# A change to a kernel

A Trainium2 kernel in raw Bass. Each change is traced through the code before it is run; then its result is given, and at the end why.

## The inputs

From the reference program:

~~~python
kernel_name = 'mk_seq_postln_d1_jaxref_r4_b59cee'
_drawn_inputs = setup_inputs
def setup_inputs(seed: int=0):
    np.random.seed(seed)
    _w = jnp.asarray
    def _L0_attn_setup():
        import jax, jax.numpy as jnp
        import numpy as np
        IN_FEATURES = 512
        HEAD_NUM = 64
        D = IN_FEATURES // HEAD_NUM
        SCALE = float(np.sqrt(D))
        key = jax.random.key(seed)
        ks = jax.random.split(key, 9)
        F = IN_FEATURES
        x = jax.random.normal(ks[0], (4, 256, F), dtype=jnp.float32)
        w = lambda k: jax.random.normal(k, (F, F), dtype=jnp.float32) * 0.02
        b = lambda k: jax.random.normal(k, (F,), dtype=jnp.float32) * 0.01
        return {'x': x, 'Wq': w(ks[1]), 'bq': b(ks[2]), 'Wk': w(ks[3]), 'bk': b(ks[4]), 'Wv': w(ks[5]), 'bv': b(ks[6]), 'Wo': w(ks[7]), 'bo': b(ks[8])}
    _L0_attn_in = _L0_attn_setup()
    def _L0_ffn_setup():
        import jax, jax.numpy as jnp
        import numpy as np
        TOPK = 6
        CAP = 256
        ROUTE_SCALE = 1.0
        key = jax.random.key(seed)
        k = jax.random.split(key, 6)
        B, T, C = (2, 512, 512)
        E, H, HS = (64, 64, 128)
        std = 0.01
        return {'x': jax.random.normal(k[0], (B, T, C), jnp.float32), 'w_gate': jax.random.normal(k[1], (C, E), jnp.float32) * std, 'w_shared_up': jax.random.normal(k[2], (C, 2 * HS), jnp.float32) * std, 'w_shared_down': jax.random.normal(k[3], (HS, C), jnp.float32) * std, 'w_up': jax.random.normal(k[4], (E, C, 2 * H), jnp.float32) * std, 'w_down': jax.random.normal(k[5], (E, H, C), jnp.float32) * std}
    _L0_ffn_in = _L0_ffn_setup()
    _d = {'L0_attn_x': _L0_attn_in['x'], 'L0_attn_Wq': _L0_attn_in['Wq'], 'L0_attn_bq': _L0_attn_in['bq'], 'L0_attn_Wk': _L0_attn_in['Wk'], 'L0_attn_bk': _L0_attn_in['bk'], 'L0_attn_Wv': _L0_attn_in['Wv'], 'L0_attn_bv': _L0_attn_in['bv'], 'L0_attn_Wo': _L0_attn_in['Wo'], 'L0_attn_bo': _L0_attn_in['bo'], 'L0_ffn_w_gate': _L0_ffn_in['w_gate'], 'L0_ffn_w_shared_up': _L0_ffn_in['w_shared_up'], 'L0_ffn_w_shared_down': _L0_ffn_in['w_shared_down'], 'L0_ffn_w_up': _L0_ffn_in['w_up'], 'L0_ffn_w_down': _L0_ffn_in['w_down']}
    _x0 = _d['L0_attn_x']
    _d['L0_attn_x'] = jax.random.normal(jax.random.fold_in(jax.random.key(seed), 1), (1, 2048, 512), dtype=_x0.dtype)
    del _x0
    return _d
def setup_inputs(seed=0):
    import zlib
    import numpy as np
    out = dict(_drawn_inputs(seed))
    spreads = {}
    factors = {'L0_attn_Wq': 8.0,
     'L0_attn_bq': 8.0,
     'L0_attn_Wk': 8.0,
     'L0_attn_bk': 8.0,
     'L0_attn_Wv': 7.693,
     'L0_attn_bv': 8.0,
     'L0_attn_Wo': 6.288,
     'L0_attn_bo': 5.907,
     'L0_ffn_w_gate': 8.0,
     'L0_ffn_w_shared_up': 8.0,
     'L0_ffn_w_shared_down': 8.0,
     'L0_ffn_w_up': 8.0,
     'L0_ffn_w_down': 8.0}
    for name, (base, spread) in spreads.items():
        noise = np.random.default_rng([zlib.crc32(name.encode()), seed]).standard_normal(out[name].shape)
        drawn = base * np.exp(spread * noise) if base else spread * noise
        out[name] = jnp.asarray(drawn.astype(out[name].dtype))
    for name, factor in factors.items():
        out[name] = (out[name] * factor).astype(out[name].dtype)
    return out
~~~

## The kernel

This version passes the check below. Parts that the changes do not touch are left out, as marked.

~~~python
from contextlib import ExitStack
import numpy as np
import concourse.bass as bass
from concourse import mybir
F32 = mybir.dt.float32
F32R = mybir.dt.float32r
BF16 = mybir.dt.bfloat16
U32 = mybir.dt.uint32
ALU = mybir.AluOpType
ACT = mybir.ActivationFunctionType
AX = mybir.AxisListType
P = 128
BANK = 512
# ... lines 14 to 24 left out
def build(nc, x, x_t, Wq, bq, Wk, bk, Wv, bv, Wo, bo, w_gate, w_sup, w_sdown, w_up, w_down, out):
    _, T, C = x.shape
    D = 64
    H = C // D
    SCALE = float(np.sqrt(8.0))
    E = w_gate.shape[2]
# ... lines 31 to 33 left out
    TOPK, CAP, EPS = 6, 256, 1e-5
    NT = T // P
    QC = 256
    QT = QC // P
    NCH = T // QC
# ... lines 39 to 41 left out
    WITH = C + TOPK
# ... lines 43 to 45 left out
    with ctx:
        def sb(name, shape, dt=F32, stack=ctx):
            return stack.enter_context(nc.sbuf_tensor(name, shape, dt))
        def sem(name):
            return ctx.enter_context(nc.semaphore(name))
        def hbm(name, shape, dt=F32):
            return nc.dram_tensor(name, shape, dt).ap()
        q_hbm = hbm("q_hbm", (H // 2, 2, P, T))
        x1_hbm = hbm("x1_hbm", (T, C))
# ... lines 55 to 60 stand in the diff
        ident = sb("ident", [P, P])
        code_row = sb("code_row", [P, NT, TOPK])
        zeros = sb("zeros", [P, ZW])
        weight_of = sb("weight_of", [P, NT, TOPK])
        half_neg = sb("half_neg", [P, 1])
        code_of = sb("code_of", [P, E], U32)
        att = ExitStack()
# ... lines 68 to 72 left out
        k_stack = sb("k_stack", [P, H, T], F32R, att)
        early = ExitStack()
        w_raw = [None] + [sb(f"w_raw{i}", [P, KC, C], F32, early) for i in (1, 2)]
        raw_k = ExitStack()
        w_raw[0] = sb("w_raw0", [P, KC, C], F32, raw_k)
# ... lines 78 to 80 left out
        q_hi.append(sb("q_hi1", [P, 2 * BANK], F32R, early))
# ... lines 82 to 87 left out
        bo_all = sb("bo_all", [P, C], F32, att)
        before = sb("before", [P, P], BF16, att)
        ones_bf = sb("ones_bf", [P, P], BF16, att)
        iota_e = sb("iota_e", [P, E], F32, att)
        count_so_far = sb("count_so_far", [P, E], BF16, att)
        row_min = sb("row_min", [P, 2, QT, 2], F32, att)
        row_sum = sb("row_sum", [P, 2, QT, 2], F32, att)
        row_inv = sb("row_inv", [P, QT], F32, att)
# ... lines 96 to 98 left out
        w_hi[0], w_lo[0] = (sb(name, [P, KC, C], F32R, pro) for name in ("w_hi0", "w_lo0"))
        v_rows = ExitStack()
        v_gap = sb("v_gap", [P, 2, C], F32, v_rows)
        v_plain = [sb(f"v_plain{i}", [P, 2, C], F32, v_rows) for i in range(2)]
        v_rows.close()
        w_hi[1], w_lo[1] = (sb(name, [P, KC, C], F32R, pro) for name in ("w_hi1", "w_lo1"))
        bias_k = sb("bias_k", [P, KC], F32, pro)
        bias_q = sb("bias_q", [P, KC], F32, pro)
        pro.close()
        prob = sb("prob", [P, 2, QT, T], F32, att)
# ... lines 109 to 114 stand in the diff
        resid = [sb(f"resid{i}", [P, WITH], F32, att) for i in range(QT)]
        x1_t = sb("x1_t", [P, KC, P], F32, att)
        moments = sb("moments", [P, 18], F32, att)
        stats = (moments[:, 0:6], moments[:, 6:12])
        mean_var, rstd = (moments[:, 12:14], moments[:, 14:16]), (moments[:, 16:17], moments[:, 17:18])
        class Routing:
            def __init__(self, name):
                small = sb(f"small{name}", [P, 1 + 4 * TOPK], F32, att)
# ... lines 123 to 125 left out
                self.score = sb(f"score{name}", [P, E], F32, att)
                self.top = sb(f"top{name}", [P, 8], F32, att)
                self.top_i = sb(f"top_i{name}", [P, 8], U32, att)
                self.picked = sb(f"picked{name}", [P, E], BF16, att)
            def over_turned(self, x1_t):
                self.x1_t = x1_t
                self.onehot = x1_t[:, 0:TOPK * E // P, :].rearrange("p a b -> p (a b)").rearrange(
                    "p (k e) -> p k e", e=E)
# ... lines 134 to 160 left out
        y_out = [sb(f"y_out{i}", [P, 2, C], F32, moe) for i in range(NY)]
        up_hi = [sb(f"up_hi{i}", [P, KC, 2 * HE], F32R, moe) for i in range(NU)]
        up_lo = [sb(f"up_lo{i}", [P, KC, 2 * HE], F32R, moe) for i in range(NU)]
        row_at = sb("row_at", [P, 2 * E], U32, moe)
        hit = [sb(f"hit{i}", [P, 2, 2, TOPK], U32, moe) for i in range(2)]
        NP, ND = 13 + DEFER, 6
        rows_hi.append(sb("rows_hi2", [P, KC, CAP], F32R, moe))
        rows_lo.append(sb("rows_lo2", [P, KC, CAP], F32R, moe))
        up_pairs += [sb(f"up_pair{i}", [P, 2, KC, 2 * HE], F32, moe) for i in range(NB // 2, 11)]
        down_w += [sb(f"down_w{i}", [2 * HE, C], F32, moe) for i in range(NB // 2, ND)]
        up_pairs += [sb(f"up_pair{i}", [P, 2, KC, 2 * HE], F32, moe) for i in range(11, 13)]
        moe.close()
        rows_hi.append(rows_behind[0])
        rows_lo.append(rows_behind[1])
        LATE_ROWS = (0, 1, 3)
        NG, BY_PE = 7, 3
        got = [sb(f"got{i}", [P, TOPK, C]) for i in range(NG)]
        f_stats = hid[0][:, 0:12].rearrange("p (t n) -> p t n", t=2)
        f_mv = hid[0][:, 12:12 + 2 * NT].rearrange("p (t n) -> p t n", n=2)
        f_rstd, f_shift = (hid[0][:, 44 + i * NT:44 + (i + 1) * NT] for i in range(2))
        g_const, g_lo, g_vlo, g_join, g_bias, g_root, g_count = (sem(f"pool_{n}") for n in (
# ... lines 182 to 192 stand in the diff
            "x_lo", "w_lo", "k_lo", "q_lo", "v_add", "v_lo"))
        v_min, v_lo, v_sum, v_inv, v_scaled = (sem(f"dve_{n}") for n in ("min", "p_lo", "sum", "inverse", "scaled"))
        v_resid, v_norm = sem("dve_resid"), sem("dve_norm")
        v_meas, v_route = [sem(f"dve_measure{j}") for j in range(2)], [sem(f"dve_route{j}") for j in range(2)]
        v_suplo, v_rlo, v_gate, v_hid, v_base = (sem(f"dve_{n}") for n in (
            "sup_lo", "rows_lo", "gate", "hid", "base"))
        v_acc, v_fin, a_out = sem("dve_acc"), sem("dve_final"), sem("act_out")
        a_diag, p_comb, v_rowat, v_code = sem("act_diag"), sem("pe_combined"), sem("dve_row_at"), sem("dve_code")
        d_x = [sem(f"dma_x{i}") for i in range(KC + 3)]
        d_w = [sem(f"dma_w{i}") for i in range(KC + 2)]
        d_bias, d_bv, d_once, d_wo, d_zero, d_sup = (sem(f"dma_{n}") for n in (
# ... lines 204 to 209 stand in the diff
        NI = SH + E
        for d in range(DEFER):
            unused = base[:, 2 * (SH - 1 + d):2 * (SH + d), :].rearrange("p t n -> p (t n)")
            up_pairs.append(unused.rearrange("p (g k h) -> p g k h", g=2, k=KC))
        d_r, d_up = [sem(f"dma_rows{b}") for b in range(NB)], [sem(f"dma_up{b}") for b in range(NP)]
        d_down = [sem(f"dma_down{b}") for b in range(ND)]
        d_yzero, d_fill = sem("dma_y_zero"), sem("dma_zero_block")
        d_y = [sem(f"dma_y{b}") for b in range(NY)]
        d_got = [sem(f"dma_got{i}") for i in range(NG)]
        d_last = [sem(f"dma_got_last{i}") for i in range(3)]
        d_o, v_last = sem("dma_out"), sem("dve_last")
        STEPS, LAG = 4, 6
        LAST = NCH * H * STEPS
        NS = NT // 2
# ... lines 224 to 250 left out
        def wait_bank(e, take, bank):
# ... lines 252 to 264 left out
            elif kind == "turn" and n % 2:
                e.wait_ge(a_copy, n // 2 + 1)
# ... lines 267 to 272 left out
            elif n < SH or n >= NI:
                e.wait_ge(v_base, n + 1 if n < SH else n - E + 1)
# ... lines 275 to 310 left out
        y_pieces = y_hbm.rearrange("(g p t) n -> g p (t n)", p=P, t=2)
        NZ, Z_EARLY = T * TOPK // (2 * P), 39
# ... lines 313 to 315 left out
        def prologue_over(e):
            e.wait_ge(p_v, NS)
            e.wait_ge(v_vlo, NS)
            e.wait_ge(g_vlo, NS)
            e.wait_ge(a_vhi, 2 * NS)
# ... lines 321 to 327 left out
        def attention_over(e):
            e.wait_ge(p_scores, LAST)
            e.wait_ge(p_pv, LAST)
        def head_out(e, m):
            if m % 2:
                e.wait_ge(d_feats, 16 * (m // 2 + 1))
            else:
                e.wait_ge(g_join, m + 1)
        def keys_under_rows(n):
            return (2 * (n + 1) * WITH - 1) // T
        def head_used(e, h):
            e.wait_ge(p_scores, (END * H + h) * STEPS + STEPS)
# ... lines 340 to 369 left out
        def load_rows(e, n):
# ... lines 371 to 376 left out
            elif n >= SH:
                rows_free(e, b, n - SH)
                if n < SH + NB:
                    for j in range(2):
                        e.wait_ge(d_scat[j], 16 * TOPK * NCH)
                e.dma_start(rows[b][:, :, :], disp_rows[n - SH]).then_inc(d_r[b], 16)
            else:
                head_used(e, keys_under_rows(n))
                e.wait_ge(d_st, 16 * (NT - 4))
                e.dma_start(rows[b][:, :, 0:C], x1_rows[n]).then_inc(d_r[b], 16)
        def up_w(g):
            return up_pairs[g // 2 % NP][:, g % 2, :, :]
        def load_up(e, pair):
# ... lines 390 to 394 left out
            elif pair >= NB // 2:
# ... lines 396 to 398 left out
                if 11 <= pair < 13:
                    e.wait_ge(p_proj, 2 * NCH)
# ... lines 401 to 404 left out
                if pair == 12:
                    for j in range(2):
                        e.wait_ge(v_route[j], K_ROUTE * NCH)
# ... lines 408 to 421 left out
        LAST_TILE, BESIDE, PIECES = NT - 1, NT - 4, 3
# ... lines 423 to 439 left out
        def sync(e):
# ... lines 441 to 455 left out
            e.dma_start(bv_all, bv.partition_broadcast(P)).then_inc(d_bv, 16)
            load_w(KC + 1)
            e.dma_start(wg_sb[:, :, :], w_gate[:, :, :]).then_inc(d_once, 16)
            e.dma_start(bo_all[:, :], bo.partition_broadcast(P)).then_inc(d_once, 16)
            e.wait_ge(g_const, 5)
            def zero_disp(pieces):
                for g in pieces:
                    e.dma_start(disp_pieces[g], zero_hbm).then_inc(d_zero, 16)
# ... lines 464 to 475 left out
            def load_q(m):
                c, h = divmod(m, H)
                if m >= 2:
                    e.wait_ge(p_scores, 4 * (m - 2) + 4)
# ... lines 480 to 488 left out
            def store_x1(t, j):
                e.wait_ge(v_norm, t + 1)
                e.dma_start(x1_hbm[t * P:(t + 1) * P, :], resid[j][:, 0:C]).then_inc(
# ... lines 492 to 499 left out
            def load_resid(c, j):
                if c == END:
                    head_used(e, keys_under_rows(NS - 1))
                elif c:
                    e.wait_ge(d_scat[j], 16 * TOPK * c)
                    e.wait_ge(d_st, 16 * 2 * c)
                e.dma_start(rows_of_chunk(c, j), x_tiles[c * QT + j]).then_inc(d_resid[j], 16)
            def load_for_shared(s):
# ... lines 508 to 510 left out
                elif s == 23:
                    for j in range(QT):
                        load_resid(END, j)
                elif s == 24:
                    head_used(e, 4)
                    e.dma_start(sup_w[:, :, :], w_sup[:, :, :]).then_inc(d_sup, 16)
                    e.dma_start(sdown_w[:, :], w_sdown).then_inc(d_sup, 16)
# ... lines 518 to 525 stand in the diff
                mv, uv = divmod(s - LAG - 1, STEPS)
                if mv >= 0 and uv == STEPS - 1:
                    e.wait_ge(v_scaled, mv + 1)
                    e.dma_start(moved[0:D, :], scaled[D:P, :]).then_inc(d_moved, 16)
                    if mv % H == H - 1 and mv // H < END:
                        jobs.append(chunk_end(mv // H))
                mj, uj = divmod(s - LAG - 2, STEPS)
                if mj >= 0 and uj == STEPS - 1 and mj % 2:
                    e.wait_ge(g_join, mj + 1)
                    e.dma_start(feats[D:P, (mj % H) // 2, :], moved[0:D, :]).then_inc(d_feats, 16)
                if s >= 30 and (s - 30) % 32 == 0 and (s - 30) // 32 < END:
                    load_resid((s - 30) // 32, 0)
                if s >= 40 and (s - 40) % 32 == 0:
                    load_resid((s - 40) // 32, 1)
                load_for_shared(s - END * H * STEPS)
# ... lines 541 to 550 stand in the diff
            for pair in range(NB // 2, NP):
                if pair != 12:
                    load_up(e, pair)
            for pair in range(NB // 2, ND):
                load_down(e, pair)
# ... lines 556 to 560 left out
            for n in range(SH - 2, NI):
# ... lines 562 to 564 left out
                for pair in range(ups, min(E // 2, (n + 2 * NP - SH + 4) // 2)):
# ... lines 566 to 568 left out
                if (n - SH) % 2 == 0 and ND <= pair < E // 2:
# ... lines 570 to 572 left out
            e.wait_ge(d_yzero, 16 * NZ)
            for b in range(NY):
                e.wait_ge(d_y[b], 32 * (E // NY))
# ... lines 576 to 587 left out
        def gpsimd(e):
            e.memset(ident[:, :], 0.0).then_inc(g_const, 1)
# ... lines 590 to 603 left out
            for g in range(NS):
                e.wait_ge(a_vhi, 2 * g + 2)
                src = v_plain[g % 2][:, 0, :].rearrange("p (h c) -> p h c", h=H)
                e.tensor_tensor(v_pair[:, 2 * g, :, D:P], src, v_pair[:, 2 * g, :, 0:D].bitcast(F32),
                                ALU.subtract).then_inc(g_vlo, 1)
# ... lines 609 to 620 left out
            def scatter(c, j, k):
                if k == 0:
                    e.wait_ge(v_code, 2 * c + j + 1)
                e.indirect_dma_start(
                    disp_hbm, bass.IndirectOffsetOnAxis(scat[j][:, k:k + 1], 0), sent_of_chunk(c, j), None,
                    bounds_check=E * CAP - 1, oob_is_err=False).then_inc(d_scat[j], 16)
            def chunk_end(c):
# ... lines 628 to 636 left out
                if c == 0:
                    e.wait_ge(d_zero, 16 * E)
# ... lines 639 to 667 left out
            for s in range(LAST + LAG + 2):
                r = s - LAG
                if 0 <= r < LAST and r % 2:
                    m, u = divmod(r, STEPS)
                    e.wait_ge(a_copy, r // 2 + 1)
                    e.tensor_tensor(p_lo[1][:, 2:4, :], prob[:, m % 2, :, (4 * u + 2) * P:(4 * u + 4) * P],
                                    p_hi[1][:, 2:4, :].bitcast(F32), ALU.subtract).then_inc(g_lo, 1)
                side_step(jobs)
                mv, uv = divmod(s - LAG - 1, STEPS)
# ... lines 677 to 685 left out
                if mj >= 0 and uj == STEPS - 1:
                    e.wait_ge(v_scaled, mj + 1)
# ... lines 688 to 696 left out
            for n in range(-LEAD, NI + 1):
# ... lines 698 to 706 left out
                for i in outputs_at(n):
                    if i == SH:
                        e.wait_ge(d_yzero, 16 * NZ)
# ... lines 710 to 718 left out
            for n, part in enumerate(FINAL):
# ... lines 720 to 728 left out
                e.tensor_tensor(f_shift[:, tiles], f_shift[:, tiles], f_rstd[:, tiles], ALU.mult).then_inc(g_froot, 1)
        def scalar(e):
            def split_weights(i):
# ... lines 732 to 735 left out
                e.activation(w_hi[m % 2][:, ks, :], w_raw[m][:, ks, :], ACT.Copy).then_inc(a_whi, 1)
            def split_x(i):
                g, ks = x_piece(i)
                e.wait_ge(d_x[i], 16)
                e.activation(x_hi[:, 4 * g:4 * g + 4, ks, :].rearrange("p t k q -> p k t q"),
                             x_raw[g][:, ks, :].rearrange("p k (t q) -> p k t q", t=4), ACT.Copy).then_inc(a_xhi, 1)
# ... lines 742 to 768 left out
            for g in range(NS):
# ... lines 770 to 773 left out
                for t in range(2):
                    e.activation(v_pair[:, 2 * g + t, :, 0:D],
                                 v_plain[g % 2][:, t, :].rearrange("p (h c) -> p h c", h=H),
                                 ACT.Copy).then_inc(a_vhi, 1)
            constants_in(e)
            def flip_x1(c, j):
# ... lines 780 to 784 left out
                e.activation(routing_of(c, j).x1_t[:, :, :], bank_of(c, j)[:, :].rearrange("p (k q) -> p k q", k=KC),
                             ACT.Copy).then_inc(a_x1t, 1)
# ... lines 787 to 811 left out
            for s in range(LAST + LAG + 2):
                r = s - LAG
                m, u = divmod(r, STEPS)
                if 0 <= r < LAST:
                    view = slot_of_take("turn", r)[:, :].rearrange("p (t q) -> p t q", t=4)
                    b = u % 2
                    if r >= 2:
                        e.wait_ge(p_pv, r - 1)
                    for half in range(2):
                        two = slice(2 * half, 2 * half + 2)
                        e.wait_ge(p_turned, 2 * r + half + 1)
                        e.activation(p_hi[b][:, two, :], view[:, two, :], ACT.Copy).then_inc(a_phi, 1)
                    if u % 2:
                        e.activation(prob[:, m % 2, :, (4 * u + 2) * P:(4 * u + 4) * P], view[:, 2:4, :],
                                     ACT.Copy).then_inc(a_copy, 1)
                side_step(jobs)
                mv, uv = divmod(s - LAG - 1, STEPS)
                if mv >= 0 and uv == STEPS - 1 and mv % H == H - 1 and mv // H < END:
                    jobs.append(chunk_end(mv // H))
                if s == LAST + 4:
                    e.wait_ge(d_sup, 32)
                    head_used(e, H - 1)
                    e.activation(sup_hi[:, :, :], sup_w[:, :, :], ACT.Copy).then_inc(a_suphi, 1)
                if 3 <= s < LAST + 3:
                    me, ue = divmod(s - 3, STEPS)
                    half, j = divmod(ue, QT)
                    e.wait_ge(v_min, 4 * me + 2 + j + 1)
                    keys = prob[:, me % 2, j, half * HALF:(half + 1) * HALF]
# ... lines 840 to 850 stand in the diff
                for f in flips_at(n):
                    e.wait_ge(p_flip, f + 1)
                    if f >= LEAD:
                        e.wait_ge(p_up, f - LEAD + 1)
                    e.activation(rows_hi[f % LEAD][:, :, :],
                                 slot_of_take("flip", f)[:, :].rearrange("p (k q) -> p k q", k=KC),
                                 ACT.Copy).then_inc(a_rhi, 1)
                for g in split_at(n):
# ... lines 859 to 861 left out
                    e.activation(up_hi[g % NU][:, :, :], up_w(g), ACT.Copy).then_inc(a_uphi, 1)
# ... lines 863 to 875 left out
                for i in outputs_at(n):
                    e.wait_ge(p_down, y_pair(i))
                    y_free(e, i)
                    e.activation(y_out[i % NY][:, :, :],
                                 slot_of_take("down", i)[:, :].rearrange("p (t n) -> p t n", t=2),
                                 ACT.Copy).then_inc(a_y, 1)
                side_step(jobs)
            for d in range(DEFER):
                e.wait_ge(p_flip, NI + d + 1)
                e.wait_ge(p_up, NI)
                e.activation(rows_hi[LATE_ROWS[d]][:, :, :],
                             slot_of_take("flip", NI + d)[:, :].rearrange("p (k q) -> p k q", k=KC),
                             ACT.Copy).then_inc(a_rhi, 1)
# ... lines 889 to 893 left out
            def make_diag(u):
                if u >= 2:
                    e.wait_ge(p_comb, u - 1)
                for i, k in enumerate(by_pe(u)):
                    e.activation(diag(u, i), ident[:, :], ACT.Copy, scale=weight_of[:, u, k:k + 1]).then_inc(a_diag, 1)
# ... lines 899 to 926 left out
        def vector(e):
# ... lines 928 to 966 left out
            def add_v(g):
                e.wait_ge(p_v, g + 1)
                if g >= 2:
                    e.wait_ge(v_vlo, g - 1)
                    e.wait_ge(g_vlo, g - 1)
                e.tensor_tensor(v_plain[g % 2][:, :, :],
                                slot_of_take("v", g)[:, :].rearrange("p (t n) -> p t n", t=2),
                                bv_all.unsqueeze(1).to_broadcast([P, 2, C]), ALU.add).then_inc(v_vadd, 1)
            def low_v(g):
                e.wait_ge(a_vhi, 2 * g + 2)
                e.tensor_tensor(v_pair[:, 2 * g + 1, :, D:P],
                                v_plain[g % 2][:, 1, :].rearrange("p (h c) -> p h c", h=H),
                                v_pair[:, 2 * g + 1, :, 0:D].bitcast(F32), ALU.subtract).then_inc(v_vlo, 1)
# ... lines 980 to 996 left out
            def normalize(c, j):
                e.wait_ge(g_root, 2 * c + j + 1)
                to = rows_of_chunk(c, j)
                e.tensor_scalar(to, to, mean_var[j][:, 0:1], rstd[j][:, 0:1],
                                ALU.subtract, ALU.mult).then_inc(v_norm, 1)
# ... lines 1002 to 1015 left out
            def mark(c, j):
# ... lines 1017 to 1019 left out
                e.tensor_tensor(
                    own.onehot[:, :, :], iota_e[:, :].unsqueeze(1).to_broadcast([P, TOPK, E]),
                    own.top_f[:, :].unsqueeze(2).to_broadcast([P, TOPK, E]), ALU.is_equal).then_inc(done, 1)
# ... lines 1023 to 1029 left out
            def write_codes(c, j):
                e.scalar_tensor_tensor(
                    out=sent_of_chunk(c, j)[:, C:WITH].bitcast(U32), in0=routing_of(c, j).top_f[:, :],
                    scalar=float(CODE_E), in1=code_row[:, 2 * c + j, :], op0=ALU.mult, op1=ALU.add).then_inc(v_code, 1)
            def pick_rank(c, j):
                own, done = routing_of(c, j), v_route[j]
                e.wait_ge(p_rank, 2 * c + j + 1)
                e.tensor_tensor(own.onehot[:, :, :], own.onehot[:, :, :],
                                bank_of(c, j)[:, 0:E].unsqueeze(1).to_broadcast([P, TOPK, E]),
                                ALU.mult).then_inc(done, 1)
# ... lines 1040 to 1043 left out
            def find_slots(c, j):
                own, done, at = routing_of(c, j), v_route[j], K_ROUTE * c
                e.wait_ge(done, at + 9)
                e.tensor_scalar(own.over[:, :], own.place[:, :], float(CAP), float(SKIP), ALU.is_ge,
                                ALU.mult).then_inc(done, 1)
                e.scalar_tensor_tensor(out=own.slot_f[:, :], in0=own.top_f[:, :], scalar=float(CAP),
                                       in1=own.place[:, :], op0=ALU.mult, op1=ALU.add).then_inc(done, 1)
# ... lines 1051 to 1058 left out
            def share(c, j):
                own, done, at = routing_of(c, j), v_route[j], K_ROUTE * c
                e.wait_ge(done, at + 14)
                e.tensor_scalar(own.top[:, 0:TOPK], own.top[:, 0:TOPK], own.top_sum[:, 0:1], None,
                                ALU.mult).then_inc(done, 1)
            def keep_weights(c, j):
                own = routing_of(c, j)
                e.wait_ge(v_route[j], K_ROUTE * c + 15)
                e.scalar_tensor_tensor(out=weight_of[:, 2 * c + j, :], in0=own.place[:, :], scalar=float(CAP),
                                       in1=own.top[:, 0:TOPK], op0=ALU.is_lt, op1=ALU.mult).then_inc(v_route[j], 1)
# ... lines 1069 to 1116 left out
            for s in range(LAST + LAG + 2):
                side_step(jobs)
                r = s - LAG
                m, u = divmod(r, STEPS)
                if 0 <= r < LAST:
                    b = u % 2
                    view = slot_of_take("turn", r)[:, :].rearrange("p (t q) -> p t q", t=4)
                    for half in range(2 - u % 2):
                        two = slice(2 * half, 2 * half + 2)
                        e.wait_ge(a_phi, 2 * r + half + 1)
                        e.tensor_tensor(p_lo[b][:, two, :], view[:, two, :], p_hi[b][:, two, :].bitcast(F32),
# ... lines 1128 to 1138 stand in the diff
                    e.wait_ge(a_suphi, 1)
                    e.tensor_tensor(sup_lo[:, :, :], sup_w[:, :, :], sup_hi[:, :, :].bitcast(F32),
                                    ALU.subtract).then_inc(v_suplo, 1)
                if s < LAST:
                    ms, us = divmod(s, STEPS)
                    half, j = divmod(us, QT)
                    e.wait_ge(p_scores, s + 1)
                    if ms >= 2:
                        e.wait_ge(p_turned, 2 * ((ms - 2) * 4 + 2 * half + 1) + 2)
# ... lines 1148 to 1150 left out
                    first = row_min[:, ms % 2, j, 0:1] if half else 3.0e38
                    e.tensor_scalar(
                        prob[:, ms % 2, j, half * HALF:(half + 1) * HALF], slot_of_take("scores", s)[:, :],
                        -1.0 / SCALE, first, ALU.mult, ALU.min,
                        accum_out=row_min[:, ms % 2, j, half:half + 1]).then_inc(v_min, 1)
                if s < V_LATE:
                    low_v(NS - V_LATE - 1 + s)
                    add_v(NS - V_LATE + s)
                elif s == V_LATE + 1:
# ... lines 1160 to 1165 stand in the diff
                    e.reciprocal(row_inv[:, :], row_inv[:, :]).then_inc(v_inv, 1)
                side_step(jobs)
            def add_base(n):
                group = group_of(n)
                e.wait_ge(p_down, n + 1)
                e.tensor_tensor(base[:, 2 * group:2 * group + 2, :],
                                slot_of_take("down", n)[:, :].rearrange("p (t n) -> p t n", t=2),
                                rows[rows_of_item(n)][:, :, 0:C], ALU.add).then_inc(v_base, 1)
            attention_over(e)
            jobs = [last_end(END)]
            for n in range(-LEAD, NI + 1):
                for f in flips_at(n):
# ... lines 1178 to 1184 left out
                    e.tensor_tensor(hit[pair % 2][:, :, :, :], rows_all[:, b:b + 2, :, C:WITH].bitcast(U32),
# ... lines 1186 to 1193 left out
                if 0 <= i < NI:
# ... lines 1195 to 1198 left out
                    if i < SH:
                        e.scalar_tensor_tensor(out=gate_g[o][0:width, :], in0=gate_e[o][0:width, :], scalar=1.0,
                                               in1=gate, op0=ALU.add, op1=ALU.mult).then_inc(v_gate, 1)
                        e.wait_ge(v_gate, i + 1)
                        e.scalar_tensor_tensor(out=target, in0=gate_g[o][0:width, :], scalar=0.5, in1=value,
                                               op0=ALU.mult, op1=ALU.mult).then_inc(v_hid, 1)
                    else:
                        e.tensor_tensor(target, gate_e[o][0:width, :], value, ALU.mult).then_inc(v_hid, 1)
# ... lines 1207 to 1221 left out
            for i in range(NI, NI + DEFER):
# ... lines 1223 to 1225 left out
                e.tensor_tensor(target, gate_e[i % 2][0:width, :], value, ALU.mult).then_inc(v_hid, 1)
            for i in range(NI, NI + DEFER):
                add_base(i)
            e.wait_ge(v_base, NS)
# ... lines 1230 to 1244 left out
            for n, part in enumerate(FINAL):
# ... lines 1246 to 1259 left out
                if LAST_TILE in part:
                    e.wait_ge(g_froot, 2 * n + 1)
                    e.tensor_scalar(base[:, LAST_TILE, :], base[:, LAST_TILE, :], f_mv[:, LAST_TILE, 0:1],
                                    f_rstd[:, LAST_TILE:LAST_TILE + 1], ALU.subtract, ALU.mult).then_inc(v_last, 1)
                else:
                    e.tensor_scalar(f_shift[:, tiles], f_mv[:, tiles, 0], -1.0, None, ALU.mult).then_inc(v_fin, 1)
        def tensor(e):
            def three_products(dst, weights, moving, done=None, first=lambda k: None):
                for k in range(KC):
                    first(k)
                    for n, (a, b) in enumerate(((0, 0), (0, 1), (1, 0))):
                        made = e.matmul(dst, weights[a](k), moving[b](k), start=(k, n) == (0, 0),
                                        stop=(k, n) == (KC - 1, 2))
                if done is not None:
                    made.then_inc(done, 1)
# ... lines 1275 to 1308 left out
            misc_read, late_read = [], [(v_scaled, NCH * H)]
            def reads_of(c, j):
                return late_read if c == END and j else misc_read
            def wait_misc(reads=misc_read):
                if reads:
                    e.wait_ge(*reads[-1])
            def out_project(c, j):
# ... lines 1316 to 1319 left out
                for k in range(KC):
                    made = e.matmul(bank_of(c, j)[:, :], feats[:, k, j * P:(j + 1) * P], wo_sb[:, k, :],
                                    start=k == 0, stop=k == KC - 1)
                made.then_inc(p_proj, 1)
                reads_of(c, j).append((v_resid, 2 * c + j + 1))
            def turn_x1(c, j):
                e.wait_ge(v_norm, 2 * c + j + 1)
                wait_misc(reads_of(c, j))
                for k in range(KC):
                    made = e.transpose(bank_of(c, j)[:, k * P:(k + 1) * P], rows_of_chunk(c, j)[:, k * P:(k + 1) * P],
                                       ident[:, :])
                made.then_inc(p_x1t, 1)
                reads_of(c, j).append((a_x1t, 2 * c + j + 1))
            def gate_scores(c, j):
                wait_misc(reads_of(c, j))
                for k in range(KC):
                    made = e.matmul(bank_of(c, j)[:, 0:E], routing_of(c, j).x1_t[:, k, :], wg_sb[:, k, :],
                                    start=k == 0, stop=k == KC - 1)
                made.then_inc(p_gate, 1)
                reads_of(c, j).append((a_score, 2 * c + j + 1))
            def rank(c, j):
# ... lines 1341 to 1345 left out
                e.matmul(bank[:, 0:E], ones_bf[:, :], count_so_far[:, :], start=False, stop=True).then_inc(p_rank, 1)
# ... lines 1347 to 1377 left out
            for s in range(LAST + LAG + 2):
                r = s - LAG
                m, u = divmod(r, STEPS)
                if 0 <= r < LAST:
# ... lines 1382 to 1384 left out
                    e.wait_ge(a_exp, 4 * m + 2 * (u // 2) + 2)
                    for t in range(4):
                        for j in range(QT):
                            made = e.transpose(view[:, t, j * P:(j + 1) * P],
                                               prob[:, m % 2, j, (4 * u + t) * P:(4 * u + t + 1) * P], ident[:, :])
                        if t % 2:
                            made.then_inc(p_turned, 1)
                if s < LAST:
# ... lines 1393 to 1396 left out
                    for n in range(2):
                        wait_bank(e, ("scores", s), n)
                        keys = slice(half * HALF + n * BANK, half * HALF + (n + 1) * BANK)
                        for part in range(2):
                            made = e.matmul(slot[:, n * BANK:(n + 1) * BANK], qs[:, part, j * P:(j + 1) * P],
                                            k_stack[:, ms % H, keys], start=part == 0, stop=part == 1)
                    made.then_inc(p_scores, 1)
# ... lines 1404 to 1407 left out
                mv, uv = divmod(rv, STEPS)
                if rv >= 0 and rv < LAST:
                    b = uv % 2
                    if rv == 0:
                        e.wait_ge(a_vhi, 2 * NS)
                        e.wait_ge(v_vlo, NS)
                        e.wait_ge(g_vlo, NS)
                    if uv == 0 and mv:
                        e.wait_ge(v_scaled, mv)
                    for t in range(4):
                        if t % 2 == 0:
                            e.wait_ge(a_phi, 2 * rv + t // 2 + 1)
# ... lines 1420 to 1424 left out
                        for part, src in enumerate((p_hi[b], p_lo[b])):
                            made = e.matmul(pv_acc[:, 0:QC], v_pair[:, kt, mv % H, :], src[:, t, :],
                                            start=kt == 0 and part == 0, stop=kt == NT - 1 and part == 1)
                    made.then_inc(p_pv, 1)
# ... lines 1429 to 1442 stand in the diff
                    e.wait_ge(v_norm, NT)
                else:
                    rows_in(e, f)
                wait_bank(e, ("flip", f), 0)
                wait_bank(e, ("flip", f), 1)
                for k in range(KC):
                    for t in range(2):
                        made = e.transpose(view[:, k, t, :], rows[rows_of_item(f)][:, t, k * P:(k + 1) * P], ident[:, :])
                made.then_inc(p_flip, 1)
# ... lines 1452 to 1463 left out
            def expert_up(i):
# ... lines 1465 to 1467 left out
                else:
                    wait_misc((late_read, misc_read)[(i - SH) % 2])
# ... lines 1470 to 1473 left out
            def shared_down(n):
# ... lines 1475 to 1478 left out
                for t in range(2):
                    made = e.matmul(slot[:, t * BANK:(t + 1) * BANK], hid[n % 2][:, t * P:(t + 1) * P],
                                    sdown_w[:, :], start=True, stop=True)
                made.then_inc(p_down, 1)
            def expert_down(items):
# ... lines 1484 to 1489 left out
                for t in range(2):
                    for i in items:
                        at = slice((i - SH) % 2 * HE, ((i - SH) % 2 + 1) * HE)
                        made = e.matmul(slot_of_take("down", i)[:, t * BANK:(t + 1) * BANK],
                                        hid[pair % 2][at, t * P:(t + 1) * P], down_w[pair % ND][at, :],
                                        start=True, stop=True)
                        if t:
                            made.then_inc(p_down, 1)
# ... lines 1498 to 1520 left out
            e.wait_ge(v_base, NS)
            e.wait_ge(a_y, E)
            for u in range(NT):
                if u >= 6:
                    e.wait_ge(v_acc, acc_before(u - 6) + 1)
                if u < BESIDE:
                    e.matmul(comb(u), ident[:, :], base[:, u, :], start=True, stop=False)
                for i, k in enumerate(by_pe(u)):
                    got_in(e, u, k)
                    e.wait_ge(a_diag, diag_before(u) + i + 1)
                    made = e.matmul(comb(u), diag(u, i), got[u % NG][:, k, :], start=i == 0 and u >= BESIDE,
                                    stop=k == by_pe(u)[-1])
                made.then_inc(p_comb, 1)
# ... lines 1534 to 1540 left out
        "L0_attn_Wo", "L0_attn_bo", "L0_ffn_w_gate", "L0_ffn_w_shared_up", "L0_ffn_w_shared_down",
        "L0_ffn_w_up", "L0_ffn_w_down"]
_BLOCKED = ["L0_attn_Wq", "L0_attn_Wk", "L0_attn_Wv", "L0_attn_Wo", "L0_ffn_w_gate", "L0_ffn_w_shared_up",
            "L0_ffn_w_up"]
_OUTS = [((1, 2048, 512), "float32")]
# ... lines 1546 to 1552 stand in the diff
    def pass_in(name, a):
        a = np.ascontiguousarray(a)
        arrays[name] = a
        args.append(nc.dram_tensor(name, a.shape, mybir.dt.from_np(a.dtype), kind="ExternalInput").ap())
    for name in _INS:
# ... lines 1558 to 1560 left out
        elif name in _BLOCKED:
# ... lines 1562 to 1567 left out
    for i, (shape, dtype) in enumerate(_OUTS):
        dt = mybir.dt.from_np(np.dtype(dtype))
        args.append(nc.dram_tensor(f"out_{i}", shape, dt, kind="ExternalOutput").ap())
# ... lines 1571 to 1573 left out
~~~

## The check

Each version is built for the chip and then run in the instruction-level simulator with its race detector on. The run must end, and the outputs must be finite and agree with the reference within bounds. A version can fail by a data race, a semaphore race, a deadlock, NaN or inf, wrong values, a read of memory that it has not written, or a refusal by the build. The simulator fills memory that was never written with NaN and refuses most reads of bytes that still belong to an earlier tile. The race detector takes semaphore waits and drains, with what follows from them, as order. Queue order serves between TensorE's matmuls and transposes, except in the row-tile case below; on another engine it does not order a compute instruction's write after an earlier compute instruction's read, whatever the distance. It also counts as data races, when nothing orders them, two engines on one PSUM bank and 32-partition quadrant, reads included; two matmuls from different row tiles of one tiling mode into one bank and quadrant; and two Pool instructions in which different Q7 cores both read or both write the same 16 partitions, the cores being counted from each operand's start partition. A wait on an engine's compute instruction covers its earlier compute instructions. Most reads of SBUF or PSUM bytes last written under another tensor's name are refused, padding included.

## Change 1, to the kernel above

~~~diff
--- before.py
+++ after.py
@@ -55,6 +55,7 @@
         disp_hbm = hbm("disp_hbm", (E * CAP, WITH))
         y_hbm = hbm("y_hbm", (T * TOPK, C))
         zero_hbm = hbm("zero_hbm", (P, 2 * WITH))
+        inv_hbm = hbm("inv_hbm", (2, P, QT))
         slots = [ctx.enter_context(nc.psum_tensor(f"slot{i}", [P, 2 * BANK], F32)) for i in range(3)]
         pv_acc = ctx.enter_context(nc.psum_tensor("pv_acc", [P, BANK], F32))
         misc = ctx.enter_context(nc.psum_tensor("misc", [P, BANK], F32))
@@ -109,6 +110,7 @@
         p_hi = [sb(f"p_hi{i}", [P, 4, QC], F32R, att) for i in range(2)]
         p_lo = [sb(f"p_lo{i}", [P, 4, QC], F32R, att) for i in range(2)]
         q_stack = [sb(f"q_stack{i}", [P, 2, QC], F32R, att) for i in range(2)]
+        inv_all = sb("inv_all", [P, QC], F32, att)
         scaled = sb("scaled", [P, QC], F32, att)
         moved = sb("moved", [P, QC], F32, att)
         feats = sb("feats", [P, H // 2, QC], F32, att)
@@ -182,11 +184,11 @@
             "const", "p_lo", "v_lo", "join", "bias", "root", "count"))
         g_wlo, g_froot, v_uplo = sem("pool_up_lo"), sem("pool_final_root"), sem("dve_up_lo")
         p_k, p_q, p_v = (sem(f"pe_{n}") for n in ("k", "q", "v"))
-        p_scores, p_turned, p_pv, p_spread = (sem(f"pe_{n}") for n in ("scores", "turned", "pv", "spread"))
+        p_scores, p_turned, p_pv = (sem(f"pe_{n}") for n in ("scores", "turned", "pv"))
         p_proj, p_x1t, p_gate, p_rank = (sem(f"pe_{n}") for n in ("proj", "x1_turned", "gate", "rank"))
         p_flip, p_up, p_down = (sem(f"pe_{n}") for n in ("rows_turned", "up", "down"))
         a_xhi, a_whi, a_khi, a_qhi, a_vhi = (sem(f"act_{n}") for n in ("x_hi", "w_hi", "k_hi", "q_hi", "v_hi"))
-        a_exp, a_phi, a_copy, a_spread = (sem(f"act_{n}") for n in ("exp", "p_hi", "p_copy", "spread"))
+        a_exp, a_phi, a_copy = (sem(f"act_{n}") for n in ("exp", "p_hi", "p_copy"))
         a_x1t, a_score = sem("act_x1_turned"), sem("act_score")
         a_suphi, a_rhi, a_uphi, a_gate, a_y = (sem(f"act_{n}") for n in ("sup_hi", "rows_hi", "up_hi", "gate", "y"))
         v_xlo, v_wlo, v_klo, v_qlo, v_vadd, v_vlo = (sem(f"dve_{n}") for n in (
@@ -204,6 +206,7 @@
             "bias", "bv", "once", "wo", "zero", "sup"))
         d_qst, d_q = [sem(f"dma_q_store{i}") for i in range(2)], [sem(f"dma_q{i}") for i in range(2)]
         d_moved, d_feats, d_st, d_st_late = (sem(f"dma_{n}") for n in ("moved", "feats", "x1_store", "x1_store_late"))
+        d_inv, d_spread = sem("dma_inverse_store"), sem("dma_inverse_spread")
         d_scat = [sem(f"dma_scatter{j}") for j in range(2)]
         d_resid = [sem(f"dma_resid{j}") for j in range(QT)]
         SH = NT // 2 - DEFER
@@ -518,8 +521,28 @@
                 elif s == 33:
                     for pair in range(NB // 2 - 1):
                         load_up(e, pair)
+            def store_inverse(m):
+                e.wait_ge(v_inv, m + 1)
+                if m >= 2:
+                    e.wait_ge(d_spread, 16 * (m - 1))
+                e.dma_start(inv_hbm[m % 2], row_inv[:, :]).then_inc(d_inv, 16)
+            def spread_inverse(m):
+                e.wait_ge(d_inv, 16 * (m + 1))
+                if m:
+                    e.wait_ge(v_scaled, m)
+                else:
+                    e.wait_ge(v_vlo, NS)
+                    e.wait_ge(g_vlo, NS)
+                    e.wait_ge(a_vhi, 2 * NS)
+                e.dma_start(inv_all[:, :], inv_hbm[m % 2].rearrange("p j -> (p j)").partition_broadcast(P)).then_inc(
+                    d_spread, 16)
             jobs = []
             for s in range(LAST + LAG + 2):
+                m, u = divmod(s - LAG, STEPS)
+                if 0 <= m < NCH * H and u == 1:
+                    store_inverse(m)
+                elif 0 <= m < NCH * H and u == 3:
+                    spread_inverse(m)
                 if s < LAST and s % STEPS == STEPS - 1 and s // STEPS + 2 < NCH * H:
                     load_q(s // STEPS + 2)
                 side_step(jobs)
@@ -541,10 +564,11 @@
                 if s == STEPS:
                     e.wait_ge(v_vadd, NS)
                     e.dma_start(wo_sb[:, :, :], Wo[:, :, :]).then_inc(d_wo, 16)
-                elif 2 * STEPS <= s < 2 * STEPS + E - Z_EARLY:
-                    zero_disp(range(Z_EARLY + s - 2 * STEPS, Z_EARLY + s - 2 * STEPS + 1))
-                elif s % 4 == 0 and E <= s < E + 4 * NZ:
-                    e.dma_start(y_pieces[(s - E) // 4], zero_hbm[:, 0:2 * C]).then_inc(d_yzero, 16)
+                elif s >= 2 * STEPS and s % STEPS < 2:
+                    first = Z_EARLY + 3 * (s // STEPS - 2) + 2 * (s % STEPS)
+                    zero_disp(range(first, min(first + 2 - s % STEPS, E)))
+                if s % STEPS == 1 and E <= s < E + STEPS * NZ:
+                    e.dma_start(y_pieces[(s - E) // STEPS], zero_hbm[:, 0:2 * C]).then_inc(d_yzero, 16)
                 side_step(jobs)
             for pair in range(NB // 2):
                 load_down(e, pair)
@@ -840,11 +864,6 @@
                     e.activation(keys, keys, ACT.Exp, bias=row_min[:, me % 2, j, 1:2], scale=-1.0,
                                  accum_out=row_sum[:, me % 2, j, half:half + 1]).then_inc(a_exp, 1)
                 side_step(jobs)
-                if 0 <= r < LAST and u == 3:
-                    e.wait_ge(p_spread, m + 1)
-                    if m:
-                        head_out(e, m - 1)
-                    e.activation(scaled[:, :], misc[:, 0:QC], ACT.Copy).then_inc(a_spread, 1)
             attention_over(e)
             jobs = [last_end(END)]
             for n in range(-LEAD, NI + 1):
@@ -1128,11 +1147,12 @@
                                         ALU.subtract).then_inc(v_lo, 1)
                 mv, uv = divmod(s - LAG - 1, STEPS)
                 if mv >= 0 and uv == STEPS - 1:
-                    e.wait_ge(a_spread, mv + 1)
+                    e.wait_ge(d_spread, 16 * (mv + 1))
                     e.wait_ge(p_pv, 4 * mv + 4)
                     if mv:
                         head_out(e, mv - 1)
-                    e.tensor_tensor(scaled[:, :], pv_acc[:, 0:QC], scaled[:, :], ALU.mult).then_inc(v_scaled, 1)
+                    e.tensor_tensor(scaled[:, :].rearrange("d (j p) -> d j p", j=QT), pv_acc[:, 0:QC].rearrange("d (j p) -> d j p", j=QT),
+                                    inv_all[:, :].rearrange("d (p j) -> d j p", j=QT), ALU.mult).then_inc(v_scaled, 1)
                     if mv % H == H - 1 and mv // H < END:
                         jobs.append(chunk_end(mv // H))
                 if s == LAST + 5:
@@ -1160,6 +1180,8 @@
                     low_v(NS - 1)
                 if 0 <= r < LAST and u == 1:
                     e.wait_ge(a_exp, 4 * m + 4)
+                    if m:
+                        e.wait_ge(d_inv, 16 * m)
                     e.tensor_tensor(row_inv[:, :], row_sum[:, m % 2, :, 0], row_sum[:, m % 2, :, 1],
                                     ALU.add).then_inc(v_sum, 1)
                     e.wait_ge(v_sum, m + 1)
@@ -1429,14 +1451,6 @@
                     if uv == STEPS - 1 and mv % H == H - 1 and mv // H < END:
                         jobs.append(chunk_end(mv // H))
                 side_step(jobs)
-                if 0 <= r < LAST and u == 3:
-                    e.wait_ge(v_inv, m + 1)
-                    wait_misc()
-                    for j in range(QT):
-                        made = e.transpose(misc[:, j * P:(j + 1) * P], row_inv[:, j:j + 1].to_broadcast([P, P]),
-                                           ident[:, :])
-                    made.then_inc(p_spread, 1)
-                    misc_read.append((a_spread, m + 1))
             def flip(f):
                 view = slot_of_take("flip", f)[:, :].rearrange("p (k t q) -> p k t q", k=KC, t=2)
                 if f == SH - 1:
@@ -1546,7 +1560,7 @@
 def kernel(**inputs):
     import concourse.bacc as _bacc
     from concourse.bass_utils import run_bass_kernel_spmd as _run
-    nc = _bacc.Bacc("TRN2", target_bir_lowering=False, num_devices=1)
+    nc = _bacc.Bacc("TRN2", target_bir_lowering=False, num_devices=1, dynamic_dma_scratch_size=8192)
     arrays, args = {}, []
     def by_partition(w):
         return np.moveaxis(w.reshape(w.shape[:-2] + (-1, P, w.shape[-1])), -3, -2)
~~~

### Trace

1. The hunks in order.
 - New DRAM `inv_hbm` (2, P, QT).
 - New SBUF `inv_all` [P, 256] F32, 1 KiB per partition, in `att` before `scaled`. `scaled`, `moved`, `feats`, `resid` and later `att` tiles move up 1 KiB.
 - Semaphores `p_spread` and `a_spread` leave; `d_inv` and `d_spread` enter, so the count is unchanged.
 - Sync gains `store_inverse` (u == 1) and `spread_inverse` (u == 3). Zero-fill DMAs get new steps.
 - Scalar loses its copy of `misc` into `scaled`.
 - Vector multiplies `pv_acc` by a view of `inv_all`, and waits `d_inv` before rewriting `row_inv`.
 - Tensor loses the transposes into `misc` and their `misc_read` entry.
 - The build gets `dynamic_dma_scratch_size=8192`.

2. Index order. The store puts `row_inv[p, j]` at flat p*2 + j. The broadcast puts that row on all 128 partitions, and `"d (p j) -> d j p"` reads p*2 + j at place (j, p). `pv_acc` column j*128 + p is query p of tile j, as in `view[:, t, j * P:(j + 1) * P]`. Query (j=1, p=5) uses column 133 and element 11, which is `row_inv[5, 1]`. The values match the removed transpose, which put `row_inv[:, j]` along columns j*P onward.

3. Legality. The multiply has one PSUM input and one SBUF input, both F32, with an SBUF output; one PSUM tensor input is what the Trainium skill's PSUM page allows VectorE. Both DMAs avoid PSUM. The broadcast source repeats, which a source may do, and the form is that of `bv.partition_broadcast(P)`.

4. Can two stores share `d_inv` in flight? Head 0: Vector at s=7 makes v_inv=1; Sync at s=7 stores, giving d_inv=16. Head 1: Vector at s=11 waits d_inv 16 before the add, then v_inv=2 allows the second store. So one store is in flight at a time, and the same wait orders the rewrite of `row_inv` after the DMA's read. The reciprocal is also covered, since that store had waited v_inv. Head 63 waits d_inv 1008 in the same way.

5. Can two spreads overlap on `d_spread`? Spread m waits v_scaled m; scaled(m-1) waits d_spread 16*m. Spread 1 therefore follows the full 16 of spread 0 and the read of `inv_all`. For the DRAM halves, store 2 rewrites half 0 after d_spread 16, which is spread 0. Spread m reads after d_inv 16*(m+1). These full-count waits are the order the DMA page asks for; queue order is not relied on.

6. Does `scaled` still have its write-after-read order? Vector now writes it itself after `head_out(e, mv - 1)`. For mv=1 that is g_join 1; for mv=2 it is d_feats 16, whose DMA waited `g_join, mj + 1`. The Scalar copy had that same wait, and no Scalar access of `scaled` remains. `pv_acc` is read after p_pv 4*mv+4, and PE restarts it after v_scaled.

7. Removed waits, by engine. Scalar lost p_spread. Its `row_sum` write for head me needs Vector's read for me-2, done at s=4me-1; the retained v_min wait is met by Vector instructions from s=4me+2 on, and covers earlier ones. Vector lost a_spread; its `p_lo` path still waits a_phi, and rewrites of `prob` wait p_turned plus lines left out. PE lost v_inv; its turn waits a_exp, and its slots go through `wait_bank`.

8. `misc`. Every printed remaining user registers its reader: v_resid, a_x1t, a_score. Dropping (a_spread, m+1) removes both a writer and its reader, so the next writer still waits for the last remaining reader. The first user is now `out_project(0, 0)`, later than the old first spread, which found an empty list.

9. First write of `inv_all` over prologue bytes. The m=0 branch waits v_vlo, g_vlo and a_vhi in full. `add_v` waits p_v g+1, and low_v follows it, so v_vlo NS also implies PE finished its V products. That covers `v_plain` and the operands PE read. The shifted `scaled`, `moved` and `feats` are first written after d_spread, hence after these waits; `resid` loads start at s=30 on Sync itself.

10. Later overlays. `inv_all` takes the bytes of the old `scaled`, and its last read is the same v_scaled 64 that used `scaled`. Each later byte now holds a tile from 1 KiB lower. The exact map under `up_pair11` and `up_pair12` is left out.

11. Zero fills. From s=8, k = s//4-2: k=0 gives 39, 40 and then 41; k=4 gives 51, 52, 53; k=8 at s=40 gives range(63, 64), at s=41 range(65, 64), empty. That is 25 pieces, each once, so d_zero still reaches 16*E. For y, s=65 gives 0, s=253 gives (189)//4 = 47; all 48 fall before the loop ends at 264.

12. Deadlock. Head m: v_inv and the store at s=4m+7, spread at 4m+9, scaled at 4m+10. The spread's v_scaled m belongs to 4m+6. The `load_q` beside the store at s=4m+7 waits p_scores 4m+8, produced at PE step 4m+7 from a q already loaded. At the end, store 63 is s=259, spread 261, scaled 262, all below 264. Pool waits d_zero in chunk 0, started near s=38; the last piece at Sync s=40 needs v_inv 9, which uses Pool work only up to about s=37, and g_join 8, which Pool makes in its step s=39, likely before that wait. A `load_resid` wait on d_scat can now stall Vector at s%32 == 2, earlier than d_moved did; the scatter steps are left out, though chunk starts precede these loads by 24 and 34 steps.

13. Space. Growth is 1 KiB, while the scratch argument is smaller than the 16 KiB reserve. Whether 8 KiB holds the Pool queue's descriptors is not something the Trainium skill says.

14. Weighing: no printed line yields a certain fault. The riskiest access is the spread DMA's write of `inv_all`, closed by `e.wait_ge(v_scaled, m)` and the three m=0 waits. Residual doubt lies in the moved overlays, the smaller scratch and unseen scatter steps. The forecast is a pass.

Verdict before the run: it passes the check (chance of passing: 80 in 100).

### Result

The version passed the check. It also gave the right result on a Trainium2 chip.

## Why change 1 passed

A near version failed with a data race:

~~~text
RaceCondition: Single-core race (core 0)
WRITE(inv_all) without proper synchronization with prior op READ(v_plain0) which is Pool instruction #22, but this WRITE is only synchronized with Pool instructions through #21. The current op is SDMA packets on HWDGE queue of SP (qSPDynamicHW) engines 0,1,2,3,4,5,6,7,8,9,10,11,12,13,14,15 (#86 on engine 0).
Prior Instruction I-1561 :  PL TensorTensor wait:S[act_v_hi]>=14 out=[dt.float32r@v_pair_set+12352:[[16384, 128], [128, 8], [1, 64]]] in=[dt.float32@v_plain0_set:[[1024, 128], [1, 512]], dt.float32@v_pair_set+12288:[[16384, 128], [128, 8], [1, 64]]] op=AluOpType.subtract  update:S[pool_v_lo]++1
[cut]
~~~

From that version to this one:

~~~diff
--- before.py
+++ after.py
@@ -531,4 +531,8 @@
                 if m:
                     e.wait_ge(v_scaled, m)
+                else:
+                    e.wait_ge(v_vlo, NS)
+                    e.wait_ge(g_vlo, NS)
+                    e.wait_ge(a_vhi, 2 * NS)
                 e.dma_start(inv_all[:, :], inv_hbm[m % 2].rearrange("p j -> (p j)").partition_broadcast(P)).then_inc(
                     d_spread, 16)
@@ -536,7 +540,7 @@
             for s in range(LAST + LAG + 2):
                 m, u = divmod(s - LAG, STEPS)
-                if s >= LAG and u == 1:
+                if 0 <= m < NCH * H and u == 1:
                     store_inverse(m)
-                elif s >= LAG and u == 3:
+                elif 0 <= m < NCH * H and u == 3:
                     spread_inverse(m)
                 if s < LAST and s % STEPS == STEPS - 1 and s // STEPS + 2 < NCH * H:
~~~

The change holds because the first broadcast into `inv_all` waits for the prologue readers of the bytes it overwrites. `v_rows.close()` and `pro.close()` free the V rows' space before the `att` tiles after them are placed; the near version's message shows `inv_all` on bytes of `v_plain0`.

The named reader waits `act_v_hi` for 14. In `e.wait_ge(a_vhi, 2 * g + 2)` that is g = 6, so the Pool subtract reads `v_plain[0]`. Synchronization through Pool #21 fits the order Sync already had: `e.wait_ge(v_vadd, NS)` covers `add_v(7)`, whose `e.wait_ge(g_vlo, g - 1)` covers only the first six subtracts, g = 0 to 5. The seventh, #22, was left unordered.

The new `else` branch adds `e.wait_ge(g_vlo, NS)`, with NS = 8, which covers g = 6 and 7. Its other two waits cover the Vector and Scalar readers. Later heads follow through `e.wait_ge(v_scaled, m)`. The rule, from the check and the message, is that a DMA's write needs a wait or a drain, or what follows from them, covering every earlier compute reader.

The bounds on `m` prevent a different fault: at s = 263 the near version would call `store_inverse(64)` and wait for `v_inv` 65, while Vector makes 64. That likely hang was not run.

The trace in hindsight. The forecast was right. Step 9 decided it: it named the `v_plain` bytes and the three m = 0 waits, and step 14 ranked that access as the riskiest. Step 8's "Every printed remaining user registers its reader" rested partly on left-out lines: `rank` prints its matmul into the bank, but no registration of its reader is printed. Step 10's later overlays, step 12's scatter timing and step 13's 8 KiB scratch were left open; the passing simulator run settles them for the check, and the separate right result on the chip shows no harm from them there.

To carry over. When a new DMA-written tile lands on bytes of freed prologue tiles, check that its first write waits for the last reader on every engine; here a wait on the producer's count covered the Pool reads only through g = 5.
